# A change to a kernel

A Trainium2 kernel in raw Bass. Each change is traced through the code before it is run; then its result is given, and at the end why.

## The inputs

From the reference program:

~~~python
kernel_name = 'mk_xattn_ffn_d1_seqx_r8_363d4e'
~~~

The reference program's inputs, by name, type and shape:

~~~text
x: float32 [8, 128, 128]
ctx_1024: float32 [8, 128, 128]
L0_xattn_Wq: float32 [128, 128]
L0_xattn_bq: float32 [128]
L0_xattn_Wk: float32 [128, 128]
L0_xattn_bk: float32 [128]
L0_xattn_Wv: float32 [128, 128]
L0_xattn_bv: float32 [128]
L0_xattn_Wo: float32 [128, 128]
L0_xattn_bo: float32 [128]
L0_ffn_wq: float32 [128, 128]
L0_ffn_wk: float32 [128, 128]
L0_ffn_wv: float32 [128, 128]
L0_ffn_wo: float32 [128, 128]
L0_ffn_w1: float32 [128, 512]
L0_ffn_w2: float32 [512, 128]
L0_ffn_w3: float32 [128, 512]
L0_ffn_attn_norm_w: float32 [128]
L0_ffn_ff_norm_w: float32 [128]
L0_ffn_moe_norm_w: float32 [128]
L0_ffn_router_w: float32 [128, 8]
L0_ffn_ew1: float32 [8, 128, 128]
L0_ffn_ew2: float32 [8, 128, 128]
L0_ffn_ew3: float32 [8, 128, 128]
~~~

## The kernel

This version passes the check below. Parts that the changes do not touch are left out, as marked.

~~~python
from contextlib import ExitStack
import concourse.bass as bass
from concourse import mybir
F32 = mybir.dt.float32
F32R = mybir.dt.float32r
BF16 = mybir.dt.bfloat16
ALU = mybir.AluOpType
ACT = mybir.ActivationFunctionType
AX_X = mybir.AxisListType.X
P = 128
D = 128
H = 16
DK = D // H
FF = 512
NE = 8
EH = 128
EPS = 1e-5
SCALE = 1.0 / float(DK) ** 0.5
MASKED = -1e30
TERMS = 3
SROWS = TERMS * TERMS * DK
QH = 4
NQ = H // QH
LAG_EXP, LAG_POST = 2, 4
LAG_PV = 4 * LAG_EXP + 2
GAP = 1
PROJ_A = ("wqT", "wkT", "bq", "bk")
PROJ_B = ("wvT", "woT", "fwq", "fwk", "fwv", "fwo", "router")
ROWS = ("bv", "bo", "attn_w", "ff_w", "moe_w")
def build(nc, x, ctxT, proj_a, proj_b, row_vectors, gate, up_, down, out):
    B = x.shape[0]
    NI = 2 * B
    NP = B // 2
    NC = B // 4
    NJ = FF // P + NE
    ND = FF // P
    with ExitStack() as ctx:
        def sb(name, shape, dt=F32):
            return ctx.enter_context(nc.sbuf_tensor(name, shape, dt))
        def pb(name, shape, dt=F32):
            return ctx.enter_context(nc.psum_tensor(name, shape, dt))
        def sem(name):
            return ctx.enter_context(nc.semaphore(name))
# ... lines 44 to 56 left out
        qk = sb("qk", [P, 2, 2, 2 * P])
# ... lines 58 to 73 left out
        junk = sb("junk", [P, D])
        stats = sb("stats", [P, 2, B, 6])
        mv = sb("mv", [P, 2, B, 2])
        ve = sb("ve", [P, 2, B])
        rstd = sb("rstd", [P, 2, B])
        ss = sb("ss", [P, 3, B])
        ms = sb("ms", [P, 3, B])
        rr = sb("rr", [P, 3, B])
# ... lines 82 to 94 left out
        rows = {name: rows_sb[:, n, :] for n, name in enumerate(ROWS)}
# ... lines 96 to 103 left out
        rt = sb("rt", [P, 6, 4, NE])
        rmx = sb("rmx", [P, 2, 4])
        cmp = sb("cmp", [P, 2, 4, NE, NE])
        before = sb("before", [P, NE, NE])
        gates = sb("gates", [P, B, NE])
        ff = probs[:, :, :].rearrange("p a n -> p (a n)")
        g_dense = ff[:, 0:ND * 4 * P].rearrange("p (j n) -> p j n", j=ND)
        g_exp = ff[:, ND * 4 * P:(ND + 2) * 4 * P].rearrange("p (j n) -> p j n", j=2)
        sil = ff[:, (ND + 2) * 4 * P:(ND + 4) * 4 * P].rearrange("p (j n) -> p j n", j=2)
        late = q_stack[:, 0, :, :].rearrange("p h n -> p (h n)").bitcast(F32)
        moe, f_sb, y1, y2 = (late[:, n * 4 * D:(n + 1) * 4 * D].rearrange("p (t d) -> p t d", t=4)
                             for n in range(4))
        y_out = x_sb
# ... lines 117 to 122 left out
        hu_ps = [s_qk, s_kq]
        e_ps = [o_ps, oT_ps]
        d_ps = m_ps
        scratch = nc.dram_tensor("parts_dram", (2 * NP, 1 + TERMS, P, TERMS * 2 * P), BF16, kind="Internal").ap()
# ... lines 127 to 139 left out
        dve_chain = sem("dve_chain")
# ... lines 141 to 144 left out
        ln2_stats = sem("ln2_stats")
# ... lines 146 to 153 left out
        q_split = sem("q_split")
        k_split = sem("k_split")
        k_wrap = sem("k_wrap")
        q_out = sem("q_out")
# ... lines 158 to 171 left out
        pv_done = sem("pv_done")
# ... lines 173 to 182 left out
        ss_a = sem("ss_a")
# ... lines 184 to 191 left out
        rt_shift = sem("rt_shift")
        rt_exp = sem("rt_exp")
        gates_ready = sem("gates_ready")
        up_ready = sem("up_ready")
        silu_done = sem("silu_done")
        g_ready = sem("g_ready")
        down_ready = sem("down_ready")
        acc_step = sem("acc_step")
        dense_ready = sem("dense_ready")
        dense_sb = sem("dense_sb")
        ss_f = sem("ss_f")
        rr_f = sem("rr_f")
        y1_mul = sem("y1_mul")
        y1_ready = sem("y1_ready")
        ss_m = sem("ss_m")
        rr_m = sem("rr_m")
        y2_ready = sem("y2_ready")
        y_ready = sem("y_ready")
        stored = sem("stored")
        def pair_cols(p):
            return slice(2 * P * p, 2 * P * (p + 1))
        def cols(b):
            return slice(P * b, P * (b + 1))
        def in_stack(b):
            return b // 2, slice(P * (b % 2), P * (b % 2 + 1))
        def front_of(slot):
            if slot in (1, 3):
                return 2 + slot // 2
            p, odd = divmod(slot - 2 - LAG_POST, 2)
            return NP + p if not odd and 0 <= p < NP else None
        def hfront_of(slot):
            p, odd = divmod(slot - B - GAP - 2 - LAG_POST, 2)
            return p if not odd and 0 <= p < NP else None
        def router_of(slot):
            for c in range(NC):
                if slot == NI + GAP + c:
                    return c
            return None
        SLOTS = NI + GAP + LAG_POST + 1
        def item_at(slot):
            if 0 <= slot < B:
                return slot
            return slot - GAP if B + GAP <= slot < NI + GAP else None
        def quarter_at(unit):
            i = item_at(unit // NQ)
            return None if i is None else (i, unit % NQ)
        def front_k_ps(f):
            return oT_ps[:, 0:2 * P] if f < 2 else f_ps[:, 2 * P:4 * P]
        def front_v_ps(f):
            return m_ps if f < 2 else f_ps
        def bank(q):
            return slice(4 * P * (q % 2), 4 * P * (q % 2 + 1))
        block = ctx.enter_context(nc.Block())
        @block.sync
        def _(sp):
            x_v = x.rearrange("b s d -> s b d")
            sp.dma_start(x_sb[:, 0:2, :], x_v[:, 0:2, :]).then_inc(ld_x[0], 16)
            sp.dma_start(ctxT_sb[:, 0:4 * P], ctxT[:, 0:4 * P]).then_inc(ld_ctx[0], 16)
            sp.dma_start(x_sb[:, 2:B, :], x_v[:, 2:B, :]).then_inc(ld_x[1], 16)
            sp.dma_start(ctxT_sb[:, 4 * P:], ctxT[:, 4 * P:]).then_inc(ld_ctx[1], 16)
            def store_parts(f):
                q, k = q_parts[:, f % 2], k_parts[:, f % 2]
                rotations = bass.AP(tensor=k.tensor, offset=k.offset,
                                    ap=[list(k.ap[0]), [2 * P, TERMS], [1, TERMS * 2 * P]])
                sp.wait_ge(k_split, 2 * (f + 1))
                sp.wait_ge(k_wrap, f + 1)
                sp.dma_start(scratch[f, 1:].rearrange("s p m -> p s m"), rotations).then_inc(k_out, 16)
                sp.wait_ge(q_split, f + 1)
                sp.dma_start(scratch[f, 0], q.rearrange("p t n -> p (t n)")).then_inc(q_out, 16)
            def load_stack(f):
                p = f % NP
                if f >= NP:
                    sp.wait_ge(sk_ready, NQ * (2 * (f - NP) + 2))
                for stored, dst, src in ((q_out, q_stack, [0] * TERMS), (k_out, k_stack, range(1, 1 + TERMS))):
                    sp.wait_ge(stored, 16 * (f + 1))
                    for s in range(TERMS):
                        r = slice(s * TERMS * DK, (s + 1) * TERMS * DK)
                        sp.dma_start(dst[r, p, :, :],
                                     scratch[f, src[s]].rearrange("(h d) (t n) -> (d t) h n", h=H, t=TERMS))\
                            .then_inc(stack[f], 16)
            def maxrows(i):
                sp.wait_ge(maxrow_ready, i + 1)
                p, c = in_stack(i % B)
                sp.dma_start(q_stack[SROWS:SROWS + 2, p, :, c], maxrow[:, i % 2, :])\
                    .then_inc(maxrow_in[i % 2], 16)
            store_parts(0)
            load_stack(0)
            sp.wait_ge(row_set, 1)
            sp.dma_start(k_stack[SROWS:SROWS + 2, :, :, :].rearrange("r p h n -> r (p h) n"),
                         ones_row[:, :].rearrange("r (a n) -> r a n", a=1).broadcast_to([2, NP * H, 2 * P]))\
                .then_inc(k_ones, 16)
            store_parts(1)
            load_stack(1)
            for n in range(SLOTS):
                if item_at(n - 1) is not None:
                    maxrows(item_at(n - 1))
                if n == 1:
                    sp.dma_start(gate_w[:, :], gate).then_inc(ld_up, 16)
                    sp.dma_start(up_w[:, :], up_).then_inc(ld_up, 16)
                if n == 3:
                    sp.dma_start(down_w[:, :, :].rearrange("p j d -> p (j d)"), down).then_inc(ld_down, 16)
                if front_of(n - 1) is not None:
                    load_stack(front_of(n - 1))
                if front_of(n) is not None:
                    store_parts(front_of(n))
            for c in range(NC):
                for t in range(2):
                    sp.wait_ge(y_ready, 4 * c + 2 * t + 2)
                    b = 4 * c + 2 * t
                    sp.dma_start(out.rearrange("b s d -> s b d")[:, b:b + 2, :], y_out[:, b:b + 2, :])\
                        .then_inc(stored, 16)
            sp.wait_ge(stored, 16 * 2 * NC)
        @block.gpsimd
        def _(pool):
            chain = [0]
            def link(ins):
                chain[0] += 1
                ins.then_inc(pool_chain, 1)
                pool.wait_ge(pool_chain, chain[0])
# ... lines 311 to 347 left out
                        .then_inc(wsplit, 1)
            def rstd2(b):
                pool.wait_ge(ln2_stats, b + 1)
                link(pool.tensor_scalar(ve[:, 1, b:b + 1], mv[:, 1, b, 1:2], 1.0, EPS, ALU.mult, ALU.add))
                pool.tensor_tensor(rstd[:, 1, b:b + 1], ve[:, 1, b:b + 1], half_neg[:, b:b + 1], ALU.pow)\
                    .then_inc(ln2_rstd, 1)
            def rms(kind, t):
                link(pool.tensor_scalar(ms[:, kind, t], ss[:, kind, t], 1.0 / D, EPS, ALU.mult, ALU.add))
                return pool.tensor_tensor(rr[:, kind, t], ms[:, kind, t], half_neg[:, t], ALU.pow)
            def mask(i, q):
                pool.wait_ge(exp_done, NQ * i + q + 1)
                v = probs[:, i % 2, QH * P * q:QH * P * (q + 1)].rearrange("p (h q) -> p h q", h=QH)
                pool.affine_select(out=v, in_=v, compare_op=ALU.is_ge, fill=0.0, base=0,
                                   pattern=[[0, QH], [1, P]], channel_multiplier=-1).then_inc(masked, 1)
# ... lines 362 to 414 left out
            for c in range(NC):
                pool.wait_ge(ss_f, 4 * (c + 1))
                rms(1, slice(4 * c, 4 * c + 4)).then_inc(rr_f, 1)
                for t in range(4):
                    pool.wait_ge(y1_mul, 4 * c + t + 1)
                    pool.tensor_tensor(y1[:, t, :], y1[:, t, :], xh[:, 4 * c + t, :], ALU.add)\
                        .then_inc(y1_ready, 1)
                pool.wait_ge(ss_m, 4 * (c + 1))
                rms(2, slice(4 * c, 4 * c + 4)).then_inc(rr_m, 1)
        @block.scalar
        def _(act):
            act.dma_start(pa[:, :], proj_a).then_inc(ld_pa, 16)
            act.dma_start(rows_sb[:, :, :].rearrange("p r d -> p (r d)"),
                          bass.AP(tensor=row_vectors.tensor, offset=row_vectors.offset,
                                  ap=[[0, P], [1, len(ROWS) * D]])).then_inc(ld_rows, 16)
            act.dma_start(pb_[:, :], proj_b).then_inc(ld_pb, 16)
            def evac_xnT(f):
                act.wait_ge(xnT_ps, f + 1)
                if f >= 2:
                    act.wait_ge(v_ps, f - 1)
                if f >= NP + 2:
                    act.wait_ge(xsplit, f - NP - 1)
                act.copy(inT[:, f % 2, :], f_ps[:, 0:2 * P]).then_inc(xnT_sb, 1)
            def evac_k(f):
                act.wait_ge(k_ps if f < 2 else q_ps, f + 1)
                if f >= 2:
                    act.wait_ge(k_split, 2 * (f - 1))
                if f < NP:
                    ins = act.activation(qk[:, f % 2, 1], front_k_ps(f), ACT.Identity, bias=bk_sb[:, 0:1])
                else:
                    ins = act.copy(qk[:, f % 2, 1], front_k_ps(f))
                ins.then_inc(k_sb, 1)
# ... lines 447 to 455 left out
            def exps(i, q):
                act.wait_ge(sk_ready, NQ * i + q + 1)
                if i >= 2:
                    act.wait_ge(pv_done, NQ * (i - 1))
                act.activation(probs[:, i % 2, QH * P * q:QH * P * (q + 1)], s_kq[:, bank(q)], ACT.Exp,
                               scale=SCALE).then_inc(exp_done, 1)
# ... lines 462 to 466 left out
            def evac_o(i):
                act.wait_ge(pv_done, NQ * (i + 1))
                if i >= 2:
                    act.wait_ge(oT_ready, 2 * (i - 1))
                act.copy(o_sb[:, i % 2, :], o_ps[:, :]).then_inc(o_out, 1)
            def evac_onT(i):
                act.wait_ge(onT_ready, i + 1)
                if i >= 2:
                    act.wait_ge(wo_ready, i - 1)
                act.copy(o_normT[:, i % 2, :], m_ps[:, 0:P]).then_inc(onT_sb, 1)
            def attn_out(i):
# ... lines 478 to 483 left out
                act.activation(junk[:, :], aw[:, i % 2, :], ACT.Square, accum_out=ss[:, 0, b:b + 1])\
                    .then_inc(ss_a, 1)
                act.wait_ge(ss_a, b + 1)
            evac_xnT(0)
            evac_k(0)
            evac_q(0)
            evac_k(1)
            evac_xnT(1)
            evac_q(1)
            for n in range(SLOTS):
                f, i, j = front_of(n), item_at(n - LAG_EXP), item_at(n - LAG_POST)
                pv, p = item_at(n - LAG_EXP - 1), hfront_of(n)
                if i is not None:
# ... lines 497 to 502 left out
                    evac_o(pv)
                if i is not None:
                    exps(i, 1)
                if j is not None:
                    evac_onT(j)
                if f is not None:
                    evac_k(f)
# ... lines 510 to 521 left out
                c = router_of(n)
                if c is not None:
                    act.wait_ge(rt_shift, c + 1)
                    act.activation(rt[:, 1].rearrange("p t e -> p (t e)"), rt[:, 0].rearrange("p t e -> p (t e)"),
                                   ACT.Exp).then_inc(rt_exp, 1)
            def silu(J):
                act.wait_ge(up_ready, J + 1)
                if J >= 2:
                    act.wait_ge(g_ready, J - 1)
                act.activation(sil[:, J % 2, :], hu_ps[J % 2][:, 0:4 * P], ACT.Silu).then_inc(silu_done, 1)
            def squares(kind, src, done, c):
                for t in range(4):
                    act.activation(junk[:, :], src[:, t, :], ACT.Square,
                                   accum_out=ss[:, kind, 4 * c + t:4 * c + t + 1]).then_inc(done, 1)
                    act.wait_ge(done, 4 * c + t + 1)
            for c in range(NC):
                for j in range(NJ):
                    silu(NJ * c + j)
                    if j == ND + 1:
                        act.wait_ge(dense_ready, c + 1)
                        if c:
                            act.wait_ge(y1_mul, 4 * c)
                        act.copy(f_sb[:, :, :].rearrange("p t d -> p (t d)"), d_ps[:, :]).then_inc(dense_sb, 1)
                        act.wait_ge(dense_sb, c + 1)
                        squares(1, f_sb, ss_f, c)
                act.wait_ge(acc_step, 4 * NE * (c + 1))
                squares(2, moe, ss_m, c)
        @block.tensor
        def _(pe):
            def need(sems, count):
                for s in sems:
                    pe.wait_ge(s, count)
            def front_in(f):
                if f == 1:
                    pe.wait_ge(q_sb, 1)
                if f >= 2:
                    pe.wait_ge(v_ready, f)
                src = xn if f < NP else xn2
                pe.wait_ge(ln1_ready if f < NP else ln2_ready, 2 * (f % NP) + 2)
                for t in range(2):
                    mm = pe.transpose(f_ps[:, cols(t)], src[:, 2 * (f % NP) + t, :], ident[:, :])
                mm.then_inc(xnT_ps, 1)
            def front_k(f):
                if f == 0:
                    need([ld_pa, ld_ctx[0]], 16)
                if f == 1:
                    pe.wait_ge(k_sb, 1)
                if f == 2:
                    pe.wait_ge(ld_ctx[1], 16)
                if f >= 2:
                    pe.wait_ge(xnT_sb, f + 1)
                w, src = (wts["wkT"], ctxT_sb[:, pair_cols(f)]) if f < NP else (wts["fwk"], inT[:, f % 2, :])
                pe.matmul(front_k_ps(f), w[:, :], src, start=True, stop=True).then_inc(k_ps, 1)
            def front_q(f):
                pe.wait_ge(xnT_sb, f + 1)
                w = wts["wqT"] if f < NP else wts["fwq"]
                pe.matmul(f_ps[:, 0:2 * P], w[:, :], inT[:, f % 2, :], start=True, stop=True).then_inc(q_ps, 1)
            def front_v(f):
                if f == 0:
                    pe.wait_ge(ld_pb, 16)
                if f == 1:
                    pe.wait_ge(v_ready, 1)
                if f >= 2:
                    pe.wait_ge(q_sb, f + 1)
                o = front_v_ps(f)
                for t in range(2):
                    src = ctxT_sb[:, cols(2 * f + t)] if f < NP else inT[:, f % 2, cols(t)]
                    w = wts["wvT"] if f < NP else wts["fwv"]
                    mm = pe.matmul(o[:, cols(t)], src, w[:, :], start=True, stop=True)
                    if f >= NP:
                        mm = pe.matmul(o[:, 2 * P + NE * t:2 * P + NE * (t + 1)], src,
                                       router_sb[:, :], start=True, stop=True)
                mm.then_inc(v_ps, 1)
            def scores_for_max(i, q):
                u = NQ * i + q
                if q == 0 and i % 2 == 0:
                    pe.wait_ge(stack[i // 2], 16 * 2 * TERMS)
                if u >= 2:
                    pe.wait_ge(max_done, u - 1)
                p, c = in_stack(i % B)
                causal = i >= B
                o = s_qk[:, bank(q)].rearrange("p (h k) -> p h k", h=QH)
                if causal:
                    pe.matmul(o, ident_bf[:, :],
                              causal_bf[:, :].rearrange("p (a k) -> p a k", a=1).broadcast_to([P, QH, P]),
                              start=True, stop=False, skip_group_check=True)
                for n in range(QH):
                    h = QH * q + n
                    mm = pe.matmul(o[:, n], q_stack[0:SROWS, p, h, c], k_stack[0:SROWS, p, h, c],
                                   start=not causal, stop=True, skip_group_check=causal)
                mm.then_inc(sq_ready, 1)
            def max_transpose(n, i):
                pe.wait_ge(neg_split, i + 1)
                if i == 0:
                    pe.wait_ge(v_ready, 2)
                if i >= 1:
                    pe.wait_ge(maxrow_ready, i)
                if item_at(n - 1 - LAG_POST) is not None:
                    pe.wait_ge(wo_read, item_at(n - 1 - LAG_POST) + 1)
                pe.matmul(m_ps[0:2 * H, 0:P], neg_parts[:, i % 2].rearrange("p t h -> p (t h)"), ident_bf[:, :],
                          start=True, stop=True).then_inc(maxT_ready, 1)
            def scores_for_exp(i, q):
                u = NQ * i + q
                if u == 0:
                    pe.wait_ge(k_ones, 16)
                if q == 0:
                    pe.wait_ge(maxrow_in[i % 2], 16 * (i // 2 + 1))
                if u >= 2:
                    pe.wait_ge(exp_done, u - 1)
                p, c = in_stack(i % B)
                o = s_kq[:, bank(q)]
                for n in range(QH):
                    h = QH * q + n
                    mm = pe.matmul(o[:, cols(n)], k_stack[0:SROWS + 2, p, h, c], q_stack[0:SROWS + 2, p, h, c],
                                   start=True, stop=True)
                mm.then_inc(sk_ready, 1)
            def probs_v(i, q):
                b, u = i % B, NQ * i + q
                if u == 0:
                    pe.wait_ge(ones_set, 2)
                if q == 0:
                    pe.wait_ge(v_ready, i // 2 + 1)
                if q == 0 and i >= 1:
                    pe.wait_ge(o_out, i)
                if i >= B:
                    pe.wait_ge(masked, u - NQ * B + 1)
                else:
                    pe.wait_ge(exp_done, u + 1)
                for n in range(QH):
                    h = QH * q + n
                    mm = pe.matmul(o_ps[32 * n:32 * n + DK + 1, cols(q)], v_aug[:, b, h, :],
                                   probs[:, i % 2, cols(h)], start=True, stop=True)
                mm.then_inc(pv_done, 1)
            def o_transpose(i, half):
                pe.wait_ge(o_out, i + 1)
                if i == 0:
                    pe.wait_ge(k_sb, 2)
                if i >= 1:
                    pe.wait_ge(on_ready, i)
                for g in (2 * half, 2 * half + 1):
                    mm = pe.transpose(oT_ps[:, cols(g)], o_sb[:, i % 2, cols(g)], ident[:, :])
                mm.then_inc(oT_ready, 1)
            def on_transpose(n, i):
                pe.wait_ge(on_ready, i + 1)
                if item_at(n - 1) is not None:
                    pe.wait_ge(maxrow_ready, item_at(n - 1) + 1)
                if i >= 1:
                    pe.wait_ge(wo_read, i)
                pe.transpose(m_ps[:, 0:P], o_norm[:, i % 2, :], ident[:, :]).then_inc(onT_ready, 1)
            def project_o(i):
                pe.wait_ge(onT_sb, i + 1)
                pe.matmul(m_ps[:, 0:P], o_normT[:, i % 2, :], (wts["woT"] if i < B else wts["fwo"])[:, :],
                          start=True, stop=True).then_inc(wo_ready, 1)
            def h_transpose(p):
                pe.wait_ge(v_ready, 2 * NP)
                if p >= 1:
                    pe.wait_ge(hT_sb, p)
                pe.wait_ge(h_ready, 2 * p + 2)
                for t in range(2):
                    mm = pe.transpose(f_ps[:, cols(t)], hh[:, 2 * p + t, :], ident[:, :])
                mm.then_inc(hT_psr, 1)
# ... lines 683 to 689 left out
            front_q(1)
            front_v(1)
            pe.wait_ge(consts, 3)
            for n in range(SLOTS):
                f, j, ot = front_of(n), item_at(n - LAG_POST), item_at(n - LAG_EXP - 1)
                for q in range(NQ):
                    sq, sk, pv = (quarter_at(NQ * n + q - lag) for lag in (0, NQ * LAG_EXP, LAG_PV))
                    if pv is not None and pv[1] != 0:
                        probs_v(*pv)
                    if sq is not None:
                        scores_for_max(*sq)
                    if sk is not None:
                        scores_for_exp(*sk)
                    if pv is not None and pv[1] == 0:
                        probs_v(*pv)
                    if q == 0:
                        if item_at(n - 1) is not None:
                            max_transpose(n, item_at(n - 1))
                        if f is not None:
                            front_in(f)
                    if q == 1:
                        if f is not None:
                            front_k(f)
                            front_q(f)
                        if j is not None:
                            on_transpose(n, j)
                    if q >= 2 and ot is not None:
                        o_transpose(ot, q - 2)
                    if q == 2 and j is not None:
                        project_o(j)
                    if q == 2 and hfront_of(n) is not None:
                        h_transpose(hfront_of(n))
                    if q == 3 and f is not None:
                        front_v(f)
            def up(J):
                c, j = divmod(J, NJ)
                if j == 0:
                    pe.wait_ge(hsplit, 2 * (c + 1))
                    pe.wait_ge(xsplit, 2 * (c + 1))
                if J < 2:
                    pe.wait_ge((max_done, exp_done)[J], NQ * NI)
                    pe.wait_ge(wsplit, 2 * NJ)
                else:
                    pe.wait_ge(g_ready, J - 1)
                hi, lo = (hT_hi, hT_lo) if j < ND else (xn2T_hi, xn2T_lo)
                t = slice(4 * P * c, 4 * P * (c + 1))
                for n, (w_hi, w_lo) in enumerate(((gate_hi, gate_lo), (up_hi, up_lo))):
                    o = hu_ps[J % 2][:, 4 * P * n:4 * P * (n + 1)]
                    pe.matmul(o, w_hi[:, cols(j)], hi[:, t], start=True, stop=False)
                    pe.matmul(o, w_hi[:, cols(j)], lo[:, t], start=False, stop=False)
                    mm = pe.matmul(o, w_lo[:, cols(j)], hi[:, t], start=False, stop=True)
                mm.then_inc(up_ready, 1)
# ... lines 742 to 753 left out
            def down_expert(c, e):
                k = NE * c + e
                pe.wait_ge(g_ready, NJ * c + ND + e + 1)
                if k < 2:
                    pe.wait_ge((o_out, on_ready)[k], NI)
                else:
                    pe.wait_ge(acc_step, 4 * (k - 1))
                for t in range(4):
                    mm = pe.matmul(e_ps[k % 2][:, cols(t)], g_exp[:, k % 2, cols(t)], down_w[:, ND + e, :],
                                   start=True, stop=True)
                mm.then_inc(down_ready, 1)
            for c in range(NC):
                for j in range(NJ):
                    up(NJ * c + j)
                    if j == ND:
                        down_dense(c)
                    if j > ND:
# ... lines 771 to 773 left out
        def _(dve):
            chain = [0]
            def link(ins):
                chain[0] += 1
                ins.then_inc(dve_chain, 1)
                dve.wait_ge(dve_chain, chain[0])
            def ln1_stats(p):
                dve.wait_ge(ld_x[min(p, 1)], 16)
                for b in (2 * p, 2 * p + 1):
                    link(dve.bn_stats(stats[:, 0, b, :], x_sb[:, b, :]))
                    dve.bn_aggr(mv[:, 0, b, :], stats[:, 0, b, :]).then_inc(ln_stats, 1)
            def ln1_apply(p):
                dve.wait_ge(ln_rstd, p + 1)
                for b in (2 * p, 2 * p + 1):
                    dve.tensor_scalar(xn[:, b, :], x_sb[:, b, :], mv[:, 0, b, 0:1], rstd[:, 0, b:b + 1],
                                      ALU.subtract, ALU.mult).then_inc(ln1_ready, 1)
# ... lines 790 to 798 left out
            def wrap_k(f):
                dve.wait_ge(k_split, 2 * f + 1)
                if f >= 2:
                    dve.wait_ge(k_out, 16 * (f - 1))
                dve.tensor_copy(k_parts[:, f % 2, TERMS:], k_parts[:, f % 2, 0:TERMS - 1]).then_inc(k_wrap, 1)
# ... lines 804 to 831 left out
            def normalise(i):
# ... lines 833 to 838 left out
                dve.tensor_tensor(o_norm[:, i % 2, :].rearrange("p (h d) -> p h d", h=H), v[:, :, 0:DK],
                                  rsum[:, i % 2, :].rearrange("p (h a) -> p h a", a=1).broadcast_to([P, H, DK]),
                                  ALU.mult).then_inc(on_ready, 1)
            def residual(b):
                dve.wait_ge(wo_ready, b + 1)
                dve.wait_ge(xbo_ready, b + 1)
                dve.tensor_tensor(x2[:, b, :], m_ps[:, 0:P], x_sb[:, b, :], ALU.add).then_inc(wo_read, 1)
                dve.wait_ge(wo_read, b + 1)
                link(dve.bn_stats(stats[:, 1, b, :], x2[:, b, :]))
                dve.bn_aggr(mv[:, 1, b, :], stats[:, 1, b, :]).then_inc(ln2_stats, 1)
            def ln2_apply(b):
                dve.wait_ge(ln2_rstd, b + 1)
                dve.tensor_scalar(xn2[:, b, :], x2[:, b, :], mv[:, 1, b, 0:1], rstd[:, 1, b:b + 1],
                                  ALU.subtract, ALU.mult).then_inc(ln2_ready, 1)
            def attn_norm(b):
                dve.wait_ge(rr_a, b + 1)
# ... lines 855 to 857 left out
                dve.wait_ge(awn_done, b + 1)
                dve.tensor_tensor(hh[:, b, :], awn[:, b % 2, :], xn2[:, b, :], ALU.add).then_inc(h_ready, 1)
            def route_shift(c):
                if c:
                    dve.wait_ge(gates_ready, c)
                lg = logits[:, 4 * c:4 * c + 4, :]
                dve.wait_ge(v_ready, NP + 2 * c + 2)
                link(dve.tensor_reduce(rmx[:, 0, :], lg, AX_X, ALU.max))
                dve.tensor_tensor(rt[:, 0], lg, wide(rmx[:, 0, :]), ALU.subtract).then_inc(rt_shift, 1)
            def wide(v):
                return v.rearrange("p (t a) -> p t a", a=1).broadcast_to([P, 4, NE])
            def route_gates(c):
                dve.wait_ge(rt_exp, c + 1)
                dve.wait_ge(consts, 4)
                link(dve.tensor_reduce(rmx[:, 1, :], rt[:, 1], AX_X, ALU.add))
                link(dve.reciprocal(rmx[:, 0, :], rmx[:, 1, :]))
                link(dve.tensor_tensor(rt[:, 2], rt[:, 1], wide(rmx[:, 0, :]), ALU.mult))
                for t in range(4):
                    other = rt[:, 2, t].rearrange("p (a e) -> p a e", a=1).broadcast_to([P, NE, NE])
                    own = rt[:, 2, t].rearrange("p (e a) -> p e a", a=1).broadcast_to([P, NE, NE])
                    dve.tensor_tensor(cmp[:, 0, t], other, own, ALU.is_gt)
                    link(dve.tensor_tensor(cmp[:, 1, t], other, own, ALU.is_equal))
                    link(dve.tensor_tensor(cmp[:, 1, t], cmp[:, 1, t], before[:, :, :], ALU.mult))
                link(dve.tensor_tensor(cmp[:, 0], cmp[:, 0], cmp[:, 1], ALU.add))
                link(dve.tensor_reduce(rt[:, 3], cmp[:, 0], AX_X, ALU.add))
                dve.scalar_tensor_tensor(out=gates[:, 4 * c:4 * c + 4, :].rearrange("p t e -> p (t e)"),
                                         in0=rt[:, 3].rearrange("p t e -> p (t e)"), scalar=1.5,
                                         in1=rt[:, 2].rearrange("p t e -> p (t e)"),
                                         op0=ALU.is_lt, op1=ALU.mult).then_inc(gates_ready, 1)
            ln1_stats(0)
            dve.memset(ones_row[:, :], 1.0).then_inc(row_set, 1)
            ln1_apply(0)
            dve.memset(v_aug[:, :, :, DK:DK + 1], 1.0).then_inc(ones_set, 1)
# ... lines 891 to 903 left out
            for n in range(SLOTS):
# ... lines 905 to 926 left out
                    wrap_k(f)
                if router_of(n) is not None:
                    route_shift(router_of(n))
                    route_gates(router_of(n))
            def gated(J):
                c, j = divmod(J, NJ)
                dve.wait_ge(silu_done, J + 1)
                if j < ND:
                    if c:
                        dve.wait_ge(dense_ready, c)
                    dst = g_dense[:, j, :]
                else:
                    k = NE * c + j - ND
                    if k >= 2:
                        dve.wait_ge(down_ready, k - 1)
                    dst = g_exp[:, k % 2, :]
                dve.tensor_tensor(dst, sil[:, J % 2, :], hu_ps[J % 2][:, 4 * P:8 * P], ALU.mult)\
                    .then_inc(g_ready, 1)
            def add_expert(c, e):
                k = NE * c + e
                dve.wait_ge(down_ready, k + 1)
                if e == 0 and c:
                    dve.wait_ge(y2_ready, 4 * c)
                for t in range(4):
                    g = gates[:, 4 * c + t, e:e + 1]
                    src = e_ps[k % 2][:, cols(t)]
                    if e == 0:
                        dve.tensor_scalar(moe[:, t, :], src, g, None, ALU.mult).then_inc(acc_step, 1)
                    else:
                        dve.wait_ge(acc_step, 4 * (k - 1) + t + 1)
                        dve.scalar_tensor_tensor(out=moe[:, t, :], in0=src, scalar=g, in1=moe[:, t, :],
                                                 op0=ALU.mult, op1=ALU.add).then_inc(acc_step, 1)
            for c in range(NC):
                for j in range(NJ):
                    gated(NJ * c + j)
                    if j > ND:
                        add_expert(c, j - ND - 1)
                    if j == ND + 4:
# ... lines 965 to 967 left out
                        if c:
                            dve.wait_ge(y_ready, 4 * c)
                        for t in range(4):
                            dve.scalar_tensor_tensor(out=y1[:, t, :], in0=f_sb[:, t, :],
                                                     scalar=rr[:, 1, 4 * c + t:4 * c + t + 1],
                                                     in1=rows["ff_w"][:, :], op0=ALU.mult, op1=ALU.mult)\
                                .then_inc(y1_mul, 1)
                add_expert(c, NE - 1)
                dve.wait_ge(rr_m, c + 1)
                for t in range(4):
                    dve.scalar_tensor_tensor(out=y2[:, t, :], in0=moe[:, t, :],
                                             scalar=rr[:, 2, 4 * c + t:4 * c + t + 1],
                                             in1=rows["moe_w"][:, :], op0=ALU.mult, op1=ALU.mult)\
                        .then_inc(y2_ready, 1)
                for t in range(4):
                    dve.wait_ge(y2_ready, 4 * c + t + 1)
                    dve.wait_ge(y1_ready, 4 * c + t + 1)
                    dve.tensor_tensor(y_out[:, 4 * c + t, :], y1[:, t, :], y2[:, t, :], ALU.add)\
                        .then_inc(y_ready, 1)
def kernel(**inputs):
    import numpy as _np
    import concourse.bacc as _bacc
# ... lines 990 to 995 left out
    def blocks(w):
        return w.reshape(-1, EH, D).transpose(1, 0, 2).reshape(EH, -1)
    def beside(w):
        return w.transpose(1, 0, 2).reshape(D, -1)
# ... lines 1000 to 1011 left out
    args = [nc.dram_tensor(name, v.shape, _mybir.dt.from_np(v.dtype), kind="ExternalInput").ap()
            for name, v in arrays.items()]
    y = nc.dram_tensor("out_0", a["x"].shape, _mybir.dt.float32, kind="ExternalOutput").ap()
# ... lines 1015 to 1018 left out
~~~

## The check

Each version is built for the chip and then run in the instruction-level simulator with its race detector on. The run must end, and the outputs must be finite and agree with the reference within bounds. A version can fail by a data race, a semaphore race, a deadlock, NaN or inf, wrong values, a read of memory that it has not written, or a refusal by the build. The simulator fills memory that was never written with NaN and refuses most reads of bytes that still belong to an earlier tile.

## Change 1, to the kernel above

~~~diff
--- before.py
+++ after.py
@@ -109,7 +109,7 @@
         ff = probs[:, :, :].rearrange("p a n -> p (a n)")
         g_dense = ff[:, 0:ND * 4 * P].rearrange("p (j n) -> p j n", j=ND)
         g_exp = ff[:, ND * 4 * P:(ND + 2) * 4 * P].rearrange("p (j n) -> p j n", j=2)
-        sil = ff[:, (ND + 2) * 4 * P:(ND + 4) * 4 * P].rearrange("p (j n) -> p j n", j=2)
+        sil = qk[:, :, :, :].rearrange("p a o n -> p a (o n)")
         late = q_stack[:, 0, :, :].rearrange("p h n -> p (h n)").bitcast(F32)
         moe, f_sb, y1, y2 = (late[:, n * 4 * D:(n + 1) * 4 * D].rearrange("p (t d) -> p t d", t=4)
                              for n in range(4))
@@ -224,7 +224,7 @@
             return p if not odd and 0 <= p < NP else None
         def router_of(slot):
             for c in range(NC):
-                if slot == NI + GAP + c:
+                if slot == 2 + LAG_POST + 4 * c + 3:
                     return c
             return None
         SLOTS = NI + GAP + LAG_POST + 1
@@ -239,6 +239,7 @@
             return oT_ps[:, 0:2 * P] if f < 2 else f_ps[:, 2 * P:4 * P]
         def front_v_ps(f):
             return m_ps if f < 2 else f_ps
+        EARLY = {(NI + GAP + 1, 3): 0, (NI + GAP + 2, 1): 1, (NI + GAP + 2, 3): 2, (NI + GAP + 3, 1): 3}
         def bank(q):
             return slice(4 * P * (q % 2), 4 * P * (q % 2 + 1))
         block = ctx.enter_context(nc.Block())
@@ -253,11 +254,11 @@
                 q, k = q_parts[:, f % 2], k_parts[:, f % 2]
                 rotations = bass.AP(tensor=k.tensor, offset=k.offset,
                                     ap=[list(k.ap[0]), [2 * P, TERMS], [1, TERMS * 2 * P]])
+                sp.wait_ge(q_split, f + 1)
+                sp.dma_start(scratch[f, 0], q.rearrange("p t n -> p (t n)")).then_inc(q_out, 16)
                 sp.wait_ge(k_split, 2 * (f + 1))
                 sp.wait_ge(k_wrap, f + 1)
                 sp.dma_start(scratch[f, 1:].rearrange("s p m -> p s m"), rotations).then_inc(k_out, 16)
-                sp.wait_ge(q_split, f + 1)
-                sp.dma_start(scratch[f, 0], q.rearrange("p t n -> p (t n)")).then_inc(q_out, 16)
             def load_stack(f):
                 p = f % NP
                 if f >= NP:
@@ -348,7 +349,6 @@
                         .then_inc(wsplit, 1)
             def rstd2(b):
                 pool.wait_ge(ln2_stats, b + 1)
-                link(pool.tensor_scalar(ve[:, 1, b:b + 1], mv[:, 1, b, 1:2], 1.0, EPS, ALU.mult, ALU.add))
                 pool.tensor_tensor(rstd[:, 1, b:b + 1], ve[:, 1, b:b + 1], half_neg[:, b:b + 1], ALU.pow)\
                     .then_inc(ln2_rstd, 1)
             def rms(kind, t):
@@ -419,8 +419,9 @@
                     pool.wait_ge(y1_mul, 4 * c + t + 1)
                     pool.tensor_tensor(y1[:, t, :], y1[:, t, :], xh[:, 4 * c + t, :], ALU.add)\
                         .then_inc(y1_ready, 1)
-                pool.wait_ge(ss_m, 4 * (c + 1))
-                rms(2, slice(4 * c, 4 * c + 4)).then_inc(rr_m, 1)
+                for t in range(0, 4, 2):
+                    pool.wait_ge(ss_m, 4 * c + t + 2)
+                    rms(2, slice(4 * c + t, 4 * c + t + 2)).then_inc(rr_m, 1)
         @block.scalar
         def _(act):
             act.dma_start(pa[:, :], proj_a).then_inc(ld_pa, 16)
@@ -490,6 +491,11 @@
             evac_k(1)
             evac_xnT(1)
             evac_q(1)
+            def silu(J):
+                act.wait_ge(up_ready, J + 1)
+                if J >= 2:
+                    act.wait_ge(g_ready, J - 1)
+                act.activation(sil[:, J % 2, :], hu_ps[J % 2][:, 0:4 * P], ACT.Silu).then_inc(silu_done, 1)
             for n in range(SLOTS):
                 f, i, j = front_of(n), item_at(n - LAG_EXP), item_at(n - LAG_POST)
                 pv, p = item_at(n - LAG_EXP - 1), hfront_of(n)
@@ -503,6 +509,8 @@
                     evac_o(pv)
                 if i is not None:
                     exps(i, 1)
+                if (n, 1) in EARLY:
+                    silu(EARLY[n, 1])
                 if j is not None:
                     evac_onT(j)
                 if f is not None:
@@ -522,30 +530,36 @@
                 c = router_of(n)
                 if c is not None:
                     act.wait_ge(rt_shift, c + 1)
-                    act.activation(rt[:, 1].rearrange("p t e -> p (t e)"), rt[:, 0].rearrange("p t e -> p (t e)"),
-                                   ACT.Exp).then_inc(rt_exp, 1)
-            def silu(J):
-                act.wait_ge(up_ready, J + 1)
-                if J >= 2:
-                    act.wait_ge(g_ready, J - 1)
-                act.activation(sil[:, J % 2, :], hu_ps[J % 2][:, 0:4 * P], ACT.Silu).then_inc(silu_done, 1)
-            def squares(kind, src, done, c):
+                    act.activation(rt[:, 4 + c].rearrange("p t e -> p (t e)"),
+                                   rt[:, 2 + c].rearrange("p t e -> p (t e)"), ACT.Exp).then_inc(rt_exp, 1)
+                if (n, 3) in EARLY:
+                    silu(EARLY[n, 3])
+            def square(kind, src, done, c, t):
+                if 4 * c + t:
+                    act.wait_ge(done, 4 * c + t)
+                act.activation(junk[:, :], src[:, t, :], ACT.Square,
+                               accum_out=ss[:, kind, 4 * c + t:4 * c + t + 1]).then_inc(done, 1)
+            def moe_squares(c):
+                act.wait_ge(ss_f, 4 * (c + 1))
                 for t in range(4):
-                    act.activation(junk[:, :], src[:, t, :], ACT.Square,
-                                   accum_out=ss[:, kind, 4 * c + t:4 * c + t + 1]).then_inc(done, 1)
-                    act.wait_ge(done, 4 * c + t + 1)
+                    act.wait_ge(acc_step, 4 * (NE * (c + 1) - 1) + t + 1)
+                    square(2, moe, ss_m, c, t)
             for c in range(NC):
                 for j in range(NJ):
-                    silu(NJ * c + j)
+                    if NJ * c + j >= len(EARLY):
+                        silu(NJ * c + j)
+                    if c and j == 1:
+                        moe_squares(c - 1)
                     if j == ND + 1:
                         act.wait_ge(dense_ready, c + 1)
                         if c:
                             act.wait_ge(y1_mul, 4 * c)
                         act.copy(f_sb[:, :, :].rearrange("p t d -> p (t d)"), d_ps[:, :]).then_inc(dense_sb, 1)
                         act.wait_ge(dense_sb, c + 1)
-                        squares(1, f_sb, ss_f, c)
-                act.wait_ge(acc_step, 4 * NE * (c + 1))
-                squares(2, moe, ss_m, c)
+                        act.wait_ge(*((ss_m, 4 * c) if c else (ss_a, B)))
+                        for t in range(4):
+                            square(1, f_sb, ss_f, c, t)
+            moe_squares(NC - 1)
         @block.tensor
         def _(pe):
             def need(sems, count):
@@ -690,37 +704,6 @@
             front_q(1)
             front_v(1)
             pe.wait_ge(consts, 3)
-            for n in range(SLOTS):
-                f, j, ot = front_of(n), item_at(n - LAG_POST), item_at(n - LAG_EXP - 1)
-                for q in range(NQ):
-                    sq, sk, pv = (quarter_at(NQ * n + q - lag) for lag in (0, NQ * LAG_EXP, LAG_PV))
-                    if pv is not None and pv[1] != 0:
-                        probs_v(*pv)
-                    if sq is not None:
-                        scores_for_max(*sq)
-                    if sk is not None:
-                        scores_for_exp(*sk)
-                    if pv is not None and pv[1] == 0:
-                        probs_v(*pv)
-                    if q == 0:
-                        if item_at(n - 1) is not None:
-                            max_transpose(n, item_at(n - 1))
-                        if f is not None:
-                            front_in(f)
-                    if q == 1:
-                        if f is not None:
-                            front_k(f)
-                            front_q(f)
-                        if j is not None:
-                            on_transpose(n, j)
-                    if q >= 2 and ot is not None:
-                        o_transpose(ot, q - 2)
-                    if q == 2 and j is not None:
-                        project_o(j)
-                    if q == 2 and hfront_of(n) is not None:
-                        h_transpose(hfront_of(n))
-                    if q == 3 and f is not None:
-                        front_v(f)
             def up(J):
                 c, j = divmod(J, NJ)
                 if j == 0:
@@ -762,9 +745,43 @@
                     mm = pe.matmul(e_ps[k % 2][:, cols(t)], g_exp[:, k % 2, cols(t)], down_w[:, ND + e, :],
                                    start=True, stop=True)
                 mm.then_inc(down_ready, 1)
+            for n in range(SLOTS):
+                f, j, ot = front_of(n), item_at(n - LAG_POST), item_at(n - LAG_EXP - 1)
+                for q in range(NQ):
+                    sq, sk, pv = (quarter_at(NQ * n + q - lag) for lag in (0, NQ * LAG_EXP, LAG_PV))
+                    if pv is not None and pv[1] != 0:
+                        probs_v(*pv)
+                    if sq is not None:
+                        scores_for_max(*sq)
+                    if sk is not None:
+                        scores_for_exp(*sk)
+                    if pv is not None and pv[1] == 0:
+                        probs_v(*pv)
+                    if q == 0:
+                        if item_at(n - 1) is not None:
+                            max_transpose(n, item_at(n - 1))
+                        if f is not None:
+                            front_in(f)
+                    if q == 1:
+                        if f is not None:
+                            front_k(f)
+                            front_q(f)
+                        if j is not None:
+                            on_transpose(n, j)
+                    if q >= 2 and ot is not None:
+                        o_transpose(ot, q - 2)
+                    if q == 2 and j is not None:
+                        project_o(j)
+                    if q == 2 and hfront_of(n) is not None:
+                        h_transpose(hfront_of(n))
+                    if q == 3 and f is not None:
+                        front_v(f)
+                    if (n, q) in EARLY:
+                        up(EARLY[n, q])
             for c in range(NC):
                 for j in range(NJ):
-                    up(NJ * c + j)
+                    if NJ * c + j >= len(EARLY):
+                        up(NJ * c + j)
                     if j == ND:
                         down_dense(c)
                     if j > ND:
@@ -845,7 +862,8 @@
                 dve.tensor_tensor(x2[:, b, :], m_ps[:, 0:P], x_sb[:, b, :], ALU.add).then_inc(wo_read, 1)
                 dve.wait_ge(wo_read, b + 1)
                 link(dve.bn_stats(stats[:, 1, b, :], x2[:, b, :]))
-                dve.bn_aggr(mv[:, 1, b, :], stats[:, 1, b, :]).then_inc(ln2_stats, 1)
+                link(dve.bn_aggr(mv[:, 1, b, :], stats[:, 1, b, :]))
+                dve.tensor_scalar(ve[:, 1, b:b + 1], mv[:, 1, b, 1:2], EPS, None, ALU.add).then_inc(ln2_stats, 1)
             def ln2_apply(b):
                 dve.wait_ge(ln2_rstd, b + 1)
                 dve.tensor_scalar(xn2[:, b, :], x2[:, b, :], mv[:, 1, b, 0:1], rstd[:, 1, b:b + 1],
@@ -858,32 +876,52 @@
                 dve.wait_ge(awn_done, b + 1)
                 dve.tensor_tensor(hh[:, b, :], awn[:, b % 2, :], xn2[:, b, :], ALU.add).then_inc(h_ready, 1)
             def route_shift(c):
-                if c:
-                    dve.wait_ge(gates_ready, c)
                 lg = logits[:, 4 * c:4 * c + 4, :]
                 dve.wait_ge(v_ready, NP + 2 * c + 2)
+                if c:
+                    dve.wait_ge(rt_shift, c)
                 link(dve.tensor_reduce(rmx[:, 0, :], lg, AX_X, ALU.max))
-                dve.tensor_tensor(rt[:, 0], lg, wide(rmx[:, 0, :]), ALU.subtract).then_inc(rt_shift, 1)
+                dve.tensor_tensor(rt[:, 2 + c], lg, wide(rmx[:, 0, :]), ALU.subtract).then_inc(rt_shift, 1)
             def wide(v):
                 return v.rearrange("p (t a) -> p t a", a=1).broadcast_to([P, 4, NE])
             def route_gates(c):
                 dve.wait_ge(rt_exp, c + 1)
+                if c:
+                    dve.wait_ge(gates_ready, c)
                 dve.wait_ge(consts, 4)
-                link(dve.tensor_reduce(rmx[:, 1, :], rt[:, 1], AX_X, ALU.add))
+                link(dve.tensor_reduce(rmx[:, 1, :], rt[:, 4 + c], AX_X, ALU.add))
                 link(dve.reciprocal(rmx[:, 0, :], rmx[:, 1, :]))
-                link(dve.tensor_tensor(rt[:, 2], rt[:, 1], wide(rmx[:, 0, :]), ALU.mult))
+                link(dve.tensor_tensor(rt[:, 0], rt[:, 4 + c], wide(rmx[:, 0, :]), ALU.mult))
                 for t in range(4):
-                    other = rt[:, 2, t].rearrange("p (a e) -> p a e", a=1).broadcast_to([P, NE, NE])
-                    own = rt[:, 2, t].rearrange("p (e a) -> p e a", a=1).broadcast_to([P, NE, NE])
+                    other = rt[:, 0, t].rearrange("p (a e) -> p a e", a=1).broadcast_to([P, NE, NE])
+                    own = rt[:, 0, t].rearrange("p (e a) -> p e a", a=1).broadcast_to([P, NE, NE])
                     dve.tensor_tensor(cmp[:, 0, t], other, own, ALU.is_gt)
                     link(dve.tensor_tensor(cmp[:, 1, t], other, own, ALU.is_equal))
                     link(dve.tensor_tensor(cmp[:, 1, t], cmp[:, 1, t], before[:, :, :], ALU.mult))
                 link(dve.tensor_tensor(cmp[:, 0], cmp[:, 0], cmp[:, 1], ALU.add))
-                link(dve.tensor_reduce(rt[:, 3], cmp[:, 0], AX_X, ALU.add))
+                link(dve.tensor_reduce(rt[:, 1], cmp[:, 0], AX_X, ALU.add))
                 dve.scalar_tensor_tensor(out=gates[:, 4 * c:4 * c + 4, :].rearrange("p t e -> p (t e)"),
-                                         in0=rt[:, 3].rearrange("p t e -> p (t e)"), scalar=1.5,
-                                         in1=rt[:, 2].rearrange("p t e -> p (t e)"),
+                                         in0=rt[:, 1].rearrange("p t e -> p (t e)"), scalar=1.5,
+                                         in1=rt[:, 0].rearrange("p t e -> p (t e)"),
                                          op0=ALU.is_lt, op1=ALU.mult).then_inc(gates_ready, 1)
+            def gated(J):
+                c, j = divmod(J, NJ)
+                dve.wait_ge(silu_done, J + 1)
+                if j < ND:
+                    if c:
+                        dve.wait_ge(dense_ready, c)
+                    else:
+                        dve.wait_ge(pv_done, NQ * (NI - 1))
+                    dst = g_dense[:, j, :]
+                else:
+                    k = NE * c + j - ND
+                    if k >= 2:
+                        dve.wait_ge(down_ready, k - 1)
+                    else:
+                        dve.wait_ge(pv_done, NQ * NI)
+                    dst = g_exp[:, k % 2, :]
+                dve.tensor_tensor(dst, sil[:, J % 2, :], hu_ps[J % 2][:, 4 * P:8 * P], ALU.mult)\
+                    .then_inc(g_ready, 1)
             ln1_stats(0)
             dve.memset(ones_row[:, :], 1.0).then_inc(row_set, 1)
             ln1_apply(0)
@@ -927,24 +965,14 @@
                     wrap_k(f)
                 if router_of(n) is not None:
                     route_shift(router_of(n))
-                    route_gates(router_of(n))
-            def gated(J):
-                c, j = divmod(J, NJ)
-                dve.wait_ge(silu_done, J + 1)
-                if j < ND:
-                    if c:
-                        dve.wait_ge(dense_ready, c)
-                    dst = g_dense[:, j, :]
-                else:
-                    k = NE * c + j - ND
-                    if k >= 2:
-                        dve.wait_ge(down_ready, k - 1)
-                    dst = g_exp[:, k % 2, :]
-                dve.tensor_tensor(dst, sil[:, J % 2, :], hu_ps[J % 2][:, 4 * P:8 * P], ALU.mult)\
-                    .then_inc(g_ready, 1)
+                if n > NI + GAP + 1:
+                    for J in (J for (slot, q), J in EARLY.items() if slot == n and q == 1 or slot == n - 1 and q == 3):
+                        gated(J)
             def add_expert(c, e):
                 k = NE * c + e
                 dve.wait_ge(down_ready, k + 1)
+                if e == 0:
+                    dve.wait_ge(gates_ready, c + 1)
                 if e == 0 and c:
                     dve.wait_ge(y2_ready, 4 * c)
                 for t in range(4):
@@ -956,9 +984,27 @@
                         dve.wait_ge(acc_step, 4 * (k - 1) + t + 1)
                         dve.scalar_tensor_tensor(out=moe[:, t, :], in0=src, scalar=g, in1=moe[:, t, :],
                                                  op0=ALU.mult, op1=ALU.add).then_inc(acc_step, 1)
+            def finish(c):
+                for t in range(4):
+                    dve.wait_ge(rr_m, 2 * c + t // 2 + 1)
+                    dve.scalar_tensor_tensor(out=y2[:, t, :], in0=moe[:, t, :],
+                                             scalar=rr[:, 2, 4 * c + t:4 * c + t + 1],
+                                             in1=rows["moe_w"][:, :], op0=ALU.mult, op1=ALU.mult)\
+                        .then_inc(y2_ready, 1)
+                    if t % 2:
+                        for u in (t - 1, t):
+                            dve.wait_ge(y2_ready, 4 * c + u + 1)
+                            dve.wait_ge(y1_ready, 4 * c + u + 1)
+                            dve.tensor_tensor(y_out[:, 4 * c + u, :], y1[:, u, :], y2[:, u, :], ALU.add)\
+                                .then_inc(y_ready, 1)
             for c in range(NC):
                 for j in range(NJ):
-                    gated(NJ * c + j)
+                    if NJ * c + j >= len(EARLY):
+                        gated(NJ * c + j)
+                    if c and j == 2:
+                        finish(c - 1)
+                    if j == ND:
+                        route_gates(c)
                     if j > ND:
                         add_expert(c, j - ND - 1)
                     if j == ND + 4:
@@ -973,17 +1019,7 @@
                                                      in1=rows["ff_w"][:, :], op0=ALU.mult, op1=ALU.mult)\
                                 .then_inc(y1_mul, 1)
                 add_expert(c, NE - 1)
-                dve.wait_ge(rr_m, c + 1)
-                for t in range(4):
-                    dve.scalar_tensor_tensor(out=y2[:, t, :], in0=moe[:, t, :],
-                                             scalar=rr[:, 2, 4 * c + t:4 * c + t + 1],
-                                             in1=rows["moe_w"][:, :], op0=ALU.mult, op1=ALU.mult)\
-                        .then_inc(y2_ready, 1)
-                for t in range(4):
-                    dve.wait_ge(y2_ready, 4 * c + t + 1)
-                    dve.wait_ge(y1_ready, 4 * c + t + 1)
-                    dve.tensor_tensor(y_out[:, 4 * c + t, :], y1[:, t, :], y2[:, t, :], ALU.add)\
-                        .then_inc(y_ready, 1)
+            finish(NC - 1)
 def kernel(**inputs):
     import numpy as _np
     import concourse.bacc as _bacc
~~~

### Trace

1. Hunks, in order.
   - `sil` moves from `probs` to `qk`.
   - `router_of` changes its slot.
   - `EARLY` is added.
   - `store_parts` stores q before k.
   - `rstd2` loses the `ve` instruction.
   - The second pool `rms` runs in halves, so `rr_m` rises twice per c.
   - `silu` is defined earlier and called in the slot loop. The router exp uses planes 2+c and 4+c of `rt`.
   - `squares` becomes `square` and `moe_squares`, with moved `ss_f`, `ss_m` and `acc_step` waits.
   - The PE slot loop moves below the `up`/`down` definitions and calls `up` early.
   - `residual` writes `ve`.
   - `route_shift`/`route_gates` get new planes and waits.
   - `gated` moves up with `pv_done` waits and early calls. `route_gates` is called at j == ND.
   - `finish` replaces the DVE tail.

2. Sizes. `rt` has 6 planes and the highest index is 4+c, so NC = 2 fits, as the name's r8 suggests: B=8, NP=4, NI=16, NJ=12, ND=4, SLOTS=22. Items 8..15 run at slots 9..16. `EARLY` = (18,3):0, (19,1):1, (19,3):2, (20,1):3. Were NC larger, plane 4+c would overflow; the printed `front_of` and stack sizes raise no conflict with B=8.

3. `sil` shape: `qk` is [P,2,2,256] F32, which gives [P,2,512]. `silu` writes 512 values, so it fits, and DVE takes one SBUF and one PSUM input, which is legal.

4. Does `silu(0)` overwrite `qk` while it is still read? The last printed `qk` writer is `evac_k(7)` at slot 12. Its readers are the splits (bodies left out). SP waits `k_split` 16 and `q_split` 8 before storing, then `stack[7]` rises, and PE waits on it in `scores_for_max(14,0)`, long before `up(0)` raises `up_ready`. That closes the printed users. The buffer that the h transposes are evacuated into is not printed (lines 510 to 521), so no claim is made about it.

5. `up(0)` at slot 18 q3 writes `s_qk`. The last `scores_for_max(15,3)` is at slot 16, and `max_done` >= 64 covers the readers. `up(1)` at slot 19 q1 writes `s_kq`. `scores_for_exp(15,3)` is at slot 18 q3 and `exp_done` >= 64 covers it. Both tensors are separate from `o_ps`, `m_ps` and `f_ps`, so no bank is shared.

6. Does `up(0)` block for ever? It needs `hsplit` 2 and `xsplit` 2. `hfront_of` gives p=0 and p=1 at slots 15 and 17, both before slot 18. `wsplit` must reach 24; its pool schedule is left out, so this stays unseen.

7. Slot 19 cycle test.
   - PE q1: `probs_v(15,3)`, `on_transpose(14)`, `up(1)`. Act: `silu(1)`, then `evac_onT(14)`. PE q2 `project_o(14)` then proceeds.
   - PE q3 issues `o_transpose(15,1)` before `up(2)`, which waits `g_ready` 1. DVE at the end of slot 19 runs `gated(0)` and `gated(1)`, which need `silu_done` 1 and 2; neither depends on `up(2)`.
   - Act's `silu(2)` is last in slot 19 and needs `up(2)`, which needs only `gated(0)`.
   - Slot 20: `up(3)` needs `g_ready` 2, done at slot 19. `silu(3)` needs `up_ready` 4. DVE runs `gated(2)` and `gated(3)`. The generator keeps 2 before 3, and 0 before 1. No cycle.

8. `gated(0..3)` write `g_dense`, which is `ff[0:2048]`, exactly `probs[:,0]`, used by item 14 last. `pv_done` >= 60 means items 0..14 are finished. `g_exp` lies in `probs[:,1]`, item 15; `dve.wait_ge(pv_done, NQ * NI)` covers k=0 and 1, and later k come after these in the same queue. Overlay safe.

9. `sil` reuse: `silu(J)` waits `g_ready` J-1, so `gated(J-2)` has read both `sil` and `hu_ps`. `up(J)` has the same wait.

10. Router at slots 9 and 13. It needs `v_ready` 6 and 8; `front_v(5)` is at slot 8 q3 and `front_v(7)` at slot 12 q3. The position of `take_v` is left out, but PE itself needs `v_ready` 6 at `front_in(6)`, slot 10. Act waits `rt_shift` at its slot's end, behind the work it has for that slot.

11. Router planes. Shift writes 2+c and exp writes 4+c, disjoint between c=0 and c=1; gates use 0 and 1. `rmx[:,0]`: `route_shift(1)` waits `rt_shift` 1 before overwriting it. `route_gates(0)` overwrites it at c=0 j=4, after the subtract of `route_shift(1)` with many linked DVE instructions between; the Trainium skill's ScalarE/VectorE strict FIFO account (PSUM page) and the later completed `link` waits cover that read. `route_gates(1)` waits `gates_ready` 1 before rewriting planes 0 and 1. `add_expert(c,0)` waits `gates_ready` c+1, which closes the same-engine read of `gates` that the Vector page's DRAIN warning would catch.

12. `ve`: `link(dve.bn_aggr(...))` completes before the add reads `mv`. The add raises `ln2_stats`, and pool then reads `ve`. The immediate form with `None` is the one `add_expert` uses. Value is var+EPS as before.

13. `store_parts`: q waits `q_split` f+1, k waits `k_split` and `k_wrap`. `load_stack` waits `q_out` before the q loads and `k_out` before the k loads. Of the two stores, `wrap_k` needs only `k_out` of f-2. The `split_q` waits are not printed.

14. `junk` and `ss`. c=0: wait `ss_a` 8, then each `square` waits for its predecessor. `moe_squares(0)` waits `ss_f` 4. The f squares of c=1 wait `ss_m` 4. `moe_squares(1)` waits `ss_f` 8. Every `junk` rewrite is ordered. `moe_squares(c)` waits `acc_step` 4*(8(c+1)-1)+t+1: 29..32, then 61..64, which are the last expert's increments.

15. c=1 order. Act: `silu(12)`, `silu(13)`, `moe_squares(0)`, `silu(14)`. DVE: `gated(12..14)`, `finish(0)`. `finish(0)` needs `rr_m` 1 and 2, from pool after `ss_m` 2 and 4; act gives these before `silu(14)`. Pool reaches that point after `y1_mul` 4, issued at c=0 j=8. No cycle. `finish(1)` waits `rr_m` 3 and 4, matching two per c.

16. Buffer reuse. `moe` is rewritten by `add_expert(1,0)` after `y2_ready` 4, behind both square and `y2` reads. `y1` and `f_sb` in c=1 wait `y_ready` 4 and `y1_mul` 4; `f_sb` readers in act are covered by the `ss_f` 4 wait. `y2` in `finish(1)` follows the `y_ready` 4 wait at j=8. Stores wait 2, 4, 6 and 8 of `y_ready`, a single DVE stream.

17. Weighing. No printed line yields a fault. The riskiest new access is `silu(0)` writing `qk`, closed for printed users by the `k_split`/`q_split` waits through `stack[7]`; the unprinted h evacuation and `wsplit` schedule keep some doubt, as a race or a hang. The forecast is that the version passes.

Verdict before the run: it passes the check (chance of passing: 77 in 100).

### Result

The version passed the check.

## Why change 1 passed

A near version failed with a data race:

~~~text
RaceCondition: Single-core race (core 0)
READ(gates) without proper synchronization with prior op WRITE(gates) which is DVE instruction #294, but this READ is only synchronized with DVE instructions through #293.
Prior Instruction I-3549 : DVE TensorScalarPtr wait:S[dve_chain]>=79 out=[dt.float32@gates_set:[[64, 128], [1, 32]]] in=[dt.float32@rt_set+32:[[192, 128], [1, 32]], 1.5, dt.float32@rt_set:[[192, 128], [1, 32]]] op0=AluOpType.is_lt reverse0=False op1=AluOpType.mult reverse1=False apply_transpose=False is_tensor_scalar_addr=False is_scalar_tensor_tensor=True is_tensor_tensor_scan=False negate_second_output=False  update:S[gates_ready]++1
[cut]
~~~

From that version to this one:

~~~diff
--- before.py
+++ after.py
@@ -972,4 +972,6 @@
                 k = NE * c + e
                 dve.wait_ge(down_ready, k + 1)
+                if e == 0:
+                    dve.wait_ge(gates_ready, c + 1)
                 if e == 0 and c:
                     dve.wait_ge(y2_ready, 4 * c)
~~~

The tightest place is the read of `gates` in `add_expert(c, 0)`. The change moves `route_gates(c)` to `if j == ND:`, so `add_expert(c, 0)` follows it at j = ND + 1. Between them DVE issues only `gated` for j = ND + 1. The last instruction of `route_gates` writes `gates` with a bare `.then_inc(gates_ready, 1)`; it is not passed to `link`, so no wait inside the function covers it.

The added `if e == 0: dve.wait_ge(gates_ready, c + 1)` makes the writer's own increment the condition of the read `g = gates[:, 4 * c + t, e:e + 1]`. The near version lacks only that wait. Its message names the `gates` write, with `update:S[gates_ready]++1`, as DVE instruction #294 and says the read is synchronized only through #293. The printed output offset `gates_set` with 32 elements fits c = 0, so the reader is likely the first `tensor_scalar` of `add_expert(0, 0)`; the message does not print it.

The rule comes from the message, and the Trainium skill's Vector engine page agrees: the DRAIN does not make a same-engine read-after-write safe, and one of its measured cases is a `[P,1]` scalar operand. That page also reports that one intervening DVE op removed the stale read. `gated` is such an op here, so the checker is stricter than that measurement.

On a chip. No chip run of this version is shown, and a pass in the simulator leaves that open.

The trace in hindsight. The forecast was right. Step 11 decided it: it names the `gates_ready` c+1 wait as what closes the same-engine read of `gates`, the near version's exact fault. Step 17 then ranks "`silu(0)` writing `qk`" as riskiest instead. Step 10's slots hold: `front_of` gives NP + p at slot 6 + 2p, so front 5 is at slot 8 and front 7 at slot 12. Step 12 is wrong in one detail: `add_expert` also passes `None`, but its scalar is the operand `g`, not an immediate; the conclusion stands. The pass settles, for the simulator, the doubts left by omitted lines: the `wsplit` schedule and possible hang in step 6, the h evacuation in step 4, and the `take_v` and `split_q` positions in steps 10 and 13. B = 8 in step 2 was inferred from the name.

To carry over. When a change moves a producer close to its consumer on the Vector engine, check that a wait that covers the producer's last write, or an explicit drain, stands before the consumer, above all where that write stands outside the chaining helper and the value is read as a per-partition scalar.
